# A change to a kernel

A Trainium2 kernel in raw Bass. Each change is traced through the code before it is run; then its result is given, and at the end why.

## The inputs

The reference program's inputs, by name, type and shape:

~~~text
x: float32 [6250, 128]
src: int32 [106250]
dst: int32 [106250]
edge_weight: float32 [106250]
edge_weight1: float32 [106250, 1]
L0_gnn_Wl: float32 [128, 128]
L0_gnn_bl: float32 [128]
L0_gnn_Wr: float32 [128, 128]
L0_gnn_br: float32 [128]
L0_gnn_We: float32 [1, 128]
L0_gnn_att: float32 [128]
L0_gnn_bias_out: float32 [128]
L0_gnn_bn_gamma: float32 [128]
L0_gnn_bn_beta: float32 [128]
L1_gnn_msg_w: float32 [256, 128]
L1_gnn_msg_b: float32 [128]
L1_gnn_msg_g: float32 [128]
L1_gnn_msg_beta: float32 [128]
L1_gnn_upd_w: float32 [256, 128]
L1_gnn_upd_b: float32 [128]
L1_gnn_upd_g: float32 [128]
L1_gnn_upd_beta: float32 [128]
L1_gnn_gate_w: float32 [128, 1]
L1_gnn_gate_b: float32 [1]
~~~

## The kernel

This version passes the check below. Parts that the changes do not touch are left out, as marked.

~~~python
from contextlib import ExitStack
import concourse.bass as bass
from concourse import mybir
F32 = mybir.dt.float32
I32 = mybir.dt.int32
I16 = mybir.dt.int16
BF16 = mybir.dt.bfloat16
ALU = mybir.AluOpType
ACT = mybir.ActivationFunctionType
AX_X = mybir.AxisListType.X
P = 128
N = 6250
D = 128
E = 106250
PP = 125
NT = 50
GT = 4
GROUPS = [(t, min(t + GT, NT)) for t in range(0, NT, GT)]
NG = len(GROUPS)
# ... lines 20 to 33 left out
W = 125
NC = NT + 2
WINDOWS = -(-N // W) + 1
U = 4
# ... lines 38 to 43 left out
def gnn_layers(nc, a, out):
    with ExitStack() as ctx:
        def sb(name, shape, dt=F32):
            return ctx.enter_context(nc.sbuf_tensor(name, shape, dt))
        def sem(name):
            return ctx.enter_context(nc.semaphore(name))
# ... lines 50 to 57 left out
        psum = ctx.enter_context(nc.psum_tensor("psum", [P, 8 * 512], F32))
# ... lines 59 to 61 left out
        node_x = sb("node_x", [PP, NT, D])
# ... lines 63 to 66 left out
        dst_rows = sb("dst_rows", [PP, NC, D])
# ... lines 68 to 75 left out
        eps_col = sb("eps_col", [P, 1])
# ... lines 77 to 91 left out
        upd_w = sb("upd_w", [P, D + 1])
        upd_m = sb("upd_m", [P, D])
        upd_b = sb("upd_b", [P, D])
        gate_b = sb("gate_b", [P, 1])
        upd_g = sb("upd_g", [P, D])
        upd_beta = sb("upd_beta", [P, D])
        wmean = sb("wmean", [P, 4])
        stats = sb("stats", [PP, NT, 6])
        ln_a = sb("ln_a", [PP, NT])
        ln_b = sb("ln_b", [PP, NT])
        rstd = sb("rstd", [PP, NT])
        nmr = sb("nmr", [PP, NT])
        gate = sb("gate", [PP, NT])
# ... lines 105 to 139 left out
        rows = sb("rows", [P, 3, GT, D])
        raw_f = rows[:, 0:2, :, :].rearrange("p u t f -> p u (t f)")
        at = [0]
        def take(cols):
            lo = at[0]
            at[0] += cols
            assert at[0] <= ROOM, at[0]
            return room[:, lo:at[0]]
        xg = take(U * CH).rearrange("p (u e) -> p u e", u=U)
        dstb = take(CH).bitcast(I16).rearrange("p (u e) -> p u e", u=2)
        oht = take(CH).bitcast(BF16).rearrange("p (u e) -> p u e", u=2)
        dws = take(3 * D).bitcast(BF16).rearrange("p (u s f) -> p u s f", u=2, s=3)
        dwin = take(2 * D).rearrange("p (u f) -> p u f", u=2)
        dres = take(D)
        both = at[0]
        nmask = take(CH).bitcast(BF16).rearrange("p (u e) -> p u e", u=2)
        neg_l = take(2 * CH).rearrange("p (u e) -> p u e", u=2)
        act_m = take(2 * BC).rearrange("p (u e) -> p u e", u=2)
        m_low = take(BC)
        prob_wt = take(2 * BC).rearrange("p (u e) -> p u e", u=2)
        prob = take(2 * BC).rearrange("p (u j w) -> p u j w", u=2, j=BT)
        at[0] = both
        pm = take(2 * T * P).rearrange("p (u t w) -> p u t w", u=2, t=T)
        hgs = take(2 * BC).rearrange("p (u e) -> p u e", u=2)
        sq = take(BC)
        xz = take(2 * BC).rearrange("p (u e) -> p u e", u=2)
        zr = take(4 * BC).rearrange("p (u e) -> p u e", u=4)
# ... lines 167 to 169 left out
        raw = take(4 * CH).bitcast(I32).rearrange("p (f e) -> p f e", f=4)
        dst_f = take(CH)
        ewl = take(CH)
        ewp = take(3 * CH // 2).bitcast(BF16).rearrange("p (s e) -> p s e", s=3)
        dperm = take(CH // 2).bitcast(I16)
        crow = take(2 * P).rearrange("p (q c) -> p q c", q=2)
        ends = take(NCH)
        zeros_c = take(NCH)
        first = take(NCH)
        hit = take(NCH)
        hit2 = take(NCH)
        cstat = take(2)
        cspan = take(4)
        cint = take(1).bitcast(I32)
        pf = take(2)
        pi = take(2).bitcast(I32)
        lcol = take(7)
        lint = take(1).bitcast(I32)
        lout = take(4).bitcast(I32)
# ... lines 189 to 194 stand in the diff
        def z_bank(g):
            return banks[2 + g % NZ][0:PP, :].rearrange("p (i f) -> p i f", i=GT)
        rows_ps = [psum[:, (2 + 2 * u) * 512:(4 + 2 * u) * 512].rearrange("p (i f) -> p i f", i=GT) for u in range(2)]
        s_dve = sem("s_dve")
        s_settled = sem("s_settled")
        s_init = sem("s_init")
        s_ident = sem("s_ident")
        s_iota = sem("s_iota")
# ... lines 203 to 206 left out
        s_wb = sem("s_wb")
# ... lines 208 to 227 left out
        s_stats = sem("s_stats")
        s_var = sem("s_var")
        s_sqrt = sem("s_sqrt")
        s_norm_scale = sem("s_norm_scale")
# ... lines 232 to 237 left out
        class Pairs:
# ... lines 239 to 241 left out
            def __init__(self, n):
# ... lines 243 to 247 left out
                self.win = sem(f"win{n}")
# ... lines 249 to 254 left out
                self.sum = sem(f"sum{n}")
# ... lines 256 to 276 left out
        class MessagePairs(Pairs):
            def __init__(self, n):
# ... lines 279 to 286 left out
                self.rstd = sem(f"rstd_{n}")
# ... lines 288 to 290 left out
        msg = MessagePairs(1)
# ... lines 292 to 295 left out
        s_bnst = sem("s_bnst")
        s_bn = sem("s_bn")
        s_bn_std = sem("s_bn_std")
        s_scale = sem("s_scale")
        s_ys = sem("s_ys")
        s_yb = sem("s_yb")
        s_x1 = sem("s_x1")
        s_mtr = sem("s_mtr")
# ... lines 304 to 315 stand in the diff
        s_fin = sem("s_fin")
        s_out = sem("s_out")
        block = ctx.enter_context(nc.Block())
        def ge(eng, s, v):
            if type(v) is not int or v > 0:
                eng.wait_ge(s, v)
        def settle(eng):
            eng.sem_inc(s_settled, 1)
# ... lines 324 to 332 left out
        def turns(s, k, u, ring, n, last):
            here = (k - u) * (n // ring) + n
            return here + (last + U) * (n // ring) if s.n else here
# ... lines 336 to 351 left out
        def all_pairs(eng, slot, last, tail):
            for k in range(U):
                slot(k, k, None)
            with eng.Fori(U, last, U) as k:
                for u in range(U):
                    slot(k + u, u, None)
            for u in range(U + tail):
                slot(last + u, u % U, u - U)
# ... lines 360 to 370 left out
        first_weights = [
            (w_lr[:, 0:D], a["L0_gnn_Wl"]), (w_lr[:, D:2 * D], a["L0_gnn_Wr"]),
            (b_lr[:, 0:D], row_of(a["L0_gnn_bl"]).to_broadcast([P, D])),
            (b_lr[:, D:2 * D], row_of(a["L0_gnn_br"]).to_broadcast([P, D])),
        ]
        other_weights = [
            (we_row[:, :], a["L0_gnn_We"].to_broadcast([P, D])),
# ... lines 378 to 381 left out
            (msg_b[:, D:2 * D], row_of(a["L1_gnn_msg_b"]).to_broadcast([P, D])),
            (msg_g[:, :], row_of(a["L1_gnn_msg_g"]).to_broadcast([P, D])),
            (msg_beta[:, :], row_of(a["L1_gnn_msg_beta"]).to_broadcast([P, D])),
            (upd_w[:, 0:D], a["L1_gnn_upd_w"][0:D, :]), (upd_m[:, :], a["L1_gnn_upd_w"][D:2 * D, :]),
            (upd_w[:, D:D + 1], a["L1_gnn_gate_w"]),
            (upd_b[:, :], row_of(a["L1_gnn_upd_b"]).to_broadcast([P, D])),
            (gate_b[:, :], row_of(a["L1_gnn_gate_b"]).to_broadcast([P, 1])),
            (upd_g[:, :], row_of(a["L1_gnn_upd_g"]).to_broadcast([P, D])),
            (upd_beta[:, :], row_of(a["L1_gnn_upd_beta"]).to_broadcast([P, D])),
        ]
        NWA, NWB = len(first_weights), len(other_weights)
        @block.sync
        def _(sp):
            sp.dma_start(rec[:, 0, 0:T].bitcast(I32), a["src"][0:CH].rearrange("(p t) -> p t", t=T)).then_inc(gat.rec[0], 16)
            for q in range(NQ):
                for p0, p1 in NODE_ROWS:
                    sp.dma_start(node_x[p0:p1, q * QT:(q + 1) * QT, :],
# ... lines 399 to 402 left out
            def store_rows(n, g):
                t0, t1 = GROUPS[g]
# ... lines 405 to 415 left out
            def load_dst(s, v, c):
                sp.dma_start(dstb[:, v, :], dst_perm[bass.ds(c, 1), :].to_broadcast([P, CH])).then_inc(s.dst[v], 16)
            def load_info(s, k, u):
                sp.dma_start(pair_info[:, u, :], pair_list[bass.ds(k, 1), :].to_broadcast([P, 4])).then_inc(s.dst[u % 2], 16)
# ... lines 420 to 461 left out
            last = pair_count(sp)
# ... lines 463 to 480 left out
            sp.wait_ge(gat.state, last + U)
            settle(sp)
            for k in range(3):
                load_rec(sp, msg, chunk_of(sp, k), k)
            first_destinations(msg)
            for g, (t0, t1) in enumerate(GROUPS):
                sp.wait_ge(s_x1, g + 1)
                for p0, p1 in NODE_ROWS:
                    sp.dma_start(node_cols(x1_rows, p0, p1, t0, t1), node_x[p0:p1, t0:t1, :]).then_inc(s_x1_out, 16)
            for g in range(NG):
                store_rows(1, g)
            feed(1, msg)
            for g, (t0, t1) in enumerate(GROUPS):
                sp.wait_ge(s_fin, g + 1)
                for p0, p1 in NODE_ROWS:
                    sp.dma_start(node_cols(out, p0, p1, t0, t1), node_x[p0:p1, t0:t1, :]).then_inc(s_out, 16)
            sp.wait_ge(s_out, NG * 32)
        @block.gpsimd
        def _(pool):
# ... lines 500 to 525 left out
            def gather_pair(n, s, k, u):
                pool.wait_ge(s.rec[u], turns(s, k, u, U, 16, last))
                table = (a["x"], x1_rows)[n] if type(k) is int and k == 0 else src_table[n]
                for b, (t0, t1) in enumerate(BLK):
                    if type(k) is not int or k >= U:
                        if n == 0:
                            pool.wait_ge(s.sum, nth(k - U, b + 1))
# ... lines 533 to 540 left out
            last = 0
# ... lines 542 to 550 left out
            for to, v in other_weights:
                pool.dma_start(to, v).then_inc(s_wb, 16)
# ... lines 553 to 559 left out
            done = 10 * GT * PP
# ... lines 561 to 565 left out
            last = pair_count(pool)
            tables_stored(0)
            def first_slot(k, u, end):
                if type(k) is not int or k > 0:
                    gather_pair(0, gat, k, u)
            all_pairs(pool, first_slot, last, 0)
            pool.wait_ge(s_x1_out, NG * 32)
            def second_slot(k, u, end):
                if type(k) is int and k == 1:
# ... lines 575 to 585 stand in the diff
            t0, t1 = GROUPS[g]
            pe.wait_ge(s_norm, n * NGX + g + 1)
            ge(pe, s_ht, n * NGX + g - 1 if g > 1 else 0)
            for t in range(t0, t1):
                i = nc.tensor.transpose(turn_ps[g % 2][:, t - t0, 0:PP], node_h[:, t, :], ident[0:PP, 0:PP])
            i.then_inc(s_tr, 1)
        def project(pe, n, g, weights):
            t0, t1 = GROUPS[g]
            pe.wait_ge(s_ht, n * NGX + g + 1)
            ge(pe, s_row, n * NGX + g - 1 if g > 1 else 0)
# ... lines 596 to 598 left out
        def spread_chunks(pe):
            pe.wait_ge(s_cstat, 1)
            for q in range(2):
                i = nc.tensor.matmul(banks[7][:, q * P:q * P + NCH], cstat[0:NCH, q:q + 1].to_broadcast([NCH, P]),
# ... lines 603 to 631 left out
        def _(pe):
# ... lines 633 to 636 left out
            last = pair_count(pe)
            m_bank, logit_bank, turn_bank = banks[0:2], banks[2:4], banks[4:6]
            sum_bank = [banks[6], banks[7]]
            def gat_message(k, u, b):
# ... lines 641 to 643 left out
                if b == 0:
                    pe.wait_ge(s.oh, k + 1)
                    pe.wait_ge(s.split, k + 1)
                    pe.wait_ge(s.ew[v], turns(s, k, v, 2, 16, last))
                ge(pe, s.act, nth(k, b) - 1)
# ... lines 649 to 653 left out
                pe.wait_ge(s.xg[u][b], turns(s, k, u, U, 16 * (t1 - t0), last))
# ... lines 655 to 659 left out
            def gat_logits(k, u, b):
# ... lines 661 to 664 left out
                ge(pe, s.negl, nth(k, b) - 1)
                nc.tensor.matmul(logit_bank[c][0:W, cols], natt[:, :], act_m[:, c, cols], start=True, stop=True).then_inc(s.logit, 1)
            def gat_prob_t(k, u, b):
# ... lines 668 to 670 left out
                ge(pe, s.prob, nth(k, b) - 1)
# ... lines 672 to 674 left out
            def gat_sums(k, u, b):
# ... lines 676 to 678 left out
                if b == 0:
                    ge(pe, s.state, k - 1)
# ... lines 681 to 683 left out
                i.then_inc(s.sum, 1)
# ... lines 685 to 703 left out
            all_pairs(pe, gat_slot, last, 2)
            def turn_att(g):
                t0, t1 = GROUPS[g]
                ge(pe, s_gelu, g - 1)
# ... lines 708 to 715 left out
            def turn_back(g):
                t0, t1 = GROUPS[g]
                pe.wait_ge(s_ys, g + 1)
                ge(pe, s_x1, g - 1)
# ... lines 720 to 722 left out
            pe.wait_ge(gat.state, last + U)
# ... lines 724 to 732 left out
            def msg_message(k, u, b):
                s, v = msg, u % 2
# ... lines 735 to 739 left out
                ge(pe, s.hg, nth(k - 1, b) + 1)
                ge(pe, s.sq, nth(k - 1, b) + 1)
                if type(k) is int and k == 0:
                    pe.wait_ge(s_row, raw_group(1, b) + 1)
                pe.wait_ge(s.xg[u][b], turns(s, k, u, U, 16 * (t1 - t0), last))
# ... lines 745 to 752 left out
            def msg_sums(k, u, b):
                s = msg
                t0, t1 = BLK[b]
                pe.wait_ge(s.zr, nth(k, b) + 1)
                if b == 0:
                    pe.wait_ge(s.pm, 2 * k + 2)
                    ge(pe, s.state, k - 1)
# ... lines 760 to 763 left out
                i.then_inc(s.sum, 1)
            def msg_slot(k, u, end):
                for b in range(NB):
                    if there(k, 0, end):
                        msg_message(k, u, b)
                    lagged(msg_sums, k, u, b, 3, end)
            def update_own(g):
                t0, t1 = GROUPS[g]
                pe.wait_ge(s_row, NGX + NG)
                ge(pe, s_zh, g - 1)
# ... lines 774 to 780 stand in the diff
                    raw_turn(pe, 1, RAW_TURN.index(g))
                if g in RAW_PROJECT:
                    raw_project(pe, 1, RAW_PROJECT.index(g), msg_wc)
            pe.wait_ge(s_zh, NG)
            all_pairs(pe, msg_slot, last, 1)
            def turn_msg(g):
                t0, t1 = GROUPS[g]
                ge(pe, s_mt, g - 1)
                for t in range(t0, t1):
                    i = nc.tensor.transpose(turn_ps[g % 2][:, t - t0, 0:PP], held[:, t, :], ident[0:PP, 0:PP])
# ... lines 791 to 797 stand in the diff
                t0, t1 = GROUPS[g]
                pe.wait_ge(s_mt, g + 1)
                for t in range(t0, t1):
                    i = nc.tensor.matmul(z_bank(g)[:, t - t0, :], mt[:, g % 2, t - t0, 0:PP], upd_m[:, :],
                                         start=False, stop=(t == t1 - 1), skip_group_check=True)
                i.then_inc(s_u, 1)
            for g in (2, 3):
                own_in_bank(g)
            pe.wait_ge(msg.hg, nth(last + U, 0))
            pe.wait_ge(msg.sq, nth(last + U, 0))
            for g in (0, 1):
                own_in_bank(g)
            pe.wait_ge(msg.state, last + U)
            turn_msg(0)
            turn_msg(1)
            for g in (4, 5):
                own_in_bank(g)
            for g in range(NG):
                if 0 < g < NG - 1:
                    turn_msg(g + 1)
                if g >= NZ:
# ... lines 819 to 825 stand in the diff
        def raw_part(n):
# ... lines 827 to 833 stand in the diff
        @block.scalar
        def _(act):
            for to, v in first_weights:
                act.dma_start(to, v).then_inc(s_wa, 16)
            act.wait_ge(s_padded, 1)
            load_field(act, 1)
            def deviations(n, h):
                t0, t1 = PARTS[n][h]
                act.wait_ge(s_var, PART0[n] + h + 1)
                nc.scalar.activation(ln_b[:, t0:t1], ln_a[:, t0:t1], ACT.Sqrt, bias=eps_col[0:PP, :]).then_inc(s_sqrt, 1)
            def features(n, g):
                t0, t1 = GROUPS[g]
                act.wait_ge(s_tr, n * NGX + g + 1)
                nc.scalar.activation(feat_h[:, t0:t1, :], turn_ps[g % 2][:, 0:t1 - t0, 0:PP], ACT.Relu).then_inc(s_ht, 1)
            def norm_rows(n, g):
                t0, t1 = GROUPS[g]
                act.wait_ge(s_norm_scale, PART0[n] + part_of(n, g) + 1)
                for t in range(t0, t1):
                    i = nc.scalar.activation(node_h[:, t, :], node_x[:, t, :], ACT.Relu, bias=nmr[:, t:t + 1],
                                             scale=rstd[:, t:t + 1])
                i.then_inc(s_norm, 1)
            def weights_part(h):
# ... lines 856 to 862 left out
                nc.scalar.activation(ewp[0:NCH + 1, h, :].rearrange("c (t p) -> c t p", t=T), v, ACT.Copy).then_inc(s_ewp, 1)
            def destinations():
                act.wait_ge(s_dstf, 1)
                nc.scalar.activation(dperm[0:NCH + 1, :].rearrange("c (t p) -> c t p", t=T),
                                     dst_f[0:NCH + 1, :].rearrange("c (p t) -> c t p", t=T), ACT.Copy).then_inc(s_dperm, 1)
            def tables_of(n):
                deviations(n, 0)
# ... lines 870 to 872 left out
                if n == 1:
                    deviations(n, 1)
                for g in range(NG):
                    features(n, g)
                    if n == 0 and g + 2 < NG and part_of(0, g + 2) > part_of(0, g + 1):
                        deviations(n, part_of(0, g + 2))
                    if ahead <= g + 2 < NG:
                        norm_rows(n, g + 2)
            def raw_deviations(n):
                act.wait_ge(s_var, raw_part(n) + 1)
                nc.scalar.activation(raw_b[:, :], raw_a[:, :], ACT.Sqrt, bias=eps_col[:, :]).then_inc(s_sqrt, 1)
            def raw_norm(n, b):
                act.wait_ge(s_norm_scale, raw_part(n) + 1)
                for t in range(*BLK[b]):
                    rows_t = xg[:, 0, t * P:(t + 1) * P]
                    i = nc.scalar.activation(rows_t, rows_t, ACT.Identity, bias=raw_nmr[:, t:t + 1], scale=raw_rstd[:, t:t + 1])
                i.then_inc(s_norm, 1)
            def raw_features(n, b):
# ... lines 891 to 894 left out
                nc.scalar.activation(raw_f[:, b % 2, cols], raw_bank[b][:, cols], ACT.Relu).then_inc(s_ht, 1)
# ... lines 896 to 911 left out
            last = pair_count(act)
# ... lines 913 to 917 left out
            def split_high(s, k, u):
                v = u % 2
                act.wait_ge(s.win, k + 1)
                ge(act, s.m, nth(k - 2, NB))
                nc.scalar.activation(dws[0:W, v, 0, :], dwin[0:W, v, :], ACT.Copy).then_inc(s.hi, 1)
            def split_mid(s, k, u):
                act.wait_ge(s.res, k + 1)
                nc.scalar.activation(dws[0:W, u % 2, 1, :], dres[0:W, :], ACT.Copy).then_inc(s.mid, 1)
            def gat_low(k, u, b):
# ... lines 927 to 931 left out
                nc.scalar.activation(m_low[:, cols], m_bank[b % 2][:, cols], ACT.Copy, scale=SLOPE).then_inc(s.low, 1)
            def gat_exp(k, u, b):
# ... lines 934 to 936 left out
                ge(act, s.ptt, nth(k, b) - 1)
                if b == 0:
                    ge(act, s.state, k - 1)
                nc.scalar.activation(prob_wt[0:W, b % 2, 0:(t1 - t0) * P], neg_l[0:W, u % 2, t0 * P:t1 * P], ACT.Exp,
                                     bias=nloc[0:W, u:u + 1], scale=-1.0, accum_out=dens[0:W, u % 2, b:b + 1]).then_inc(s.pt, 1)
            def gat_prob(k, u, b):
# ... lines 943 to 946 left out
                ge(act, s.sum, nth(k, b) - 1)
                nc.scalar.activation(prob[:, c, 0:n, 0:W], turn_bank[c].rearrange("p (j w) -> p j w", w=P)[:, 0:n, 0:W],
                                     ACT.Copy).then_inc(s.prob, 1)
            def gat_shift(k, u):
                s = gat
                act.wait_ge(s.sh, k + 1)
                ge(act, s.state, k)
# ... lines 954 to 968 left out
            all_pairs(act, gat_slot, last, 2)
            def gelu(g):
                t0, t1 = GROUPS[g]
                act.wait_ge(s_yt, g + 1)
                nc.scalar.activation(feat_y[:, t0:t1, :], turn_ps[g % 2][:, 0:t1 - t0, 0:PP], ACT.Gelu,
                                     bias=gat_bias[:, :]).then_inc(s_gelu, 1)
# ... lines 975 to 977 left out
            nc.scalar.activation(bn_s[:, 0:1], bn_mv[:, 1:2], ACT.Sqrt, bias=eps_col[:, :]).then_inc(s_bn_std, 1)
            act.wait_ge(s_scale, 2)
            for g, (t0, t1) in enumerate(GROUPS):
                nc.scalar.activation(feat_y[:, t0:t1, :], feat_y[:, t0:t1, :], ACT.Identity,
                                     bias=bn_s[:, 3:4], scale=bn_s[:, 2:3]).then_inc(s_ys, 1)
            tables_of(1)
            msg_bank = banks[0:4]
            def msg_squares(k, u, b):
                s, c = msg, b % 2
                t0, t1 = BLK[b]
                act.wait_ge(s.hg, nth(k, b) + 1)
                ge(act, s.z, nth(k, b) - 1)
                for j in range(t1 - t0):
                    i = nc.scalar.activation(sq[:, j * P:(j + 1) * P], msg_bank[b][:, j * P:(j + 1) * P], ACT.Square, accum_out=var_e[:, c, j:j + 1])
                i.then_inc(s.sq, 1)
                act.wait_ge(s.sq, nth(k, b) + 1)
                nc.scalar.activation(std_e[:, c, 0:t1 - t0], var_e[:, c, 0:t1 - t0], ACT.Sqrt, bias=eps_col[:, :],
                                     scale=1.0 / D).then_inc(s.std, 1)
            def msg_relu(k, u, b):
                s = msg
# ... lines 998 to 1000 left out
                ge(act, s.sum, nth(k - 1, b) + 1)
                nc.scalar.activation(zr[:, b, cols], xz[:, b % 2, cols], ACT.Relu).then_inc(s.zr, 1)
            def msg_slot(k, u, end):
                for b in range(NB):
# ... lines 1005 to 1007 left out
                    if b == 1 and there(k, -1, end):
                        split_high(msg, k + 1, (u + 1) % U)
                    if b == 2 and there(k, -1, end):
                        split_mid(msg, k + 1, (u + 1) % U)
            def gate_of(g):
                t0, t1 = GROUPS[g]
                act.wait_ge(s_u, g + 1)
                nc.scalar.activation(gate[:, t0:t1], rows_ps[g % 2][0:PP, 0:t1 - t0, D], ACT.Sigmoid,
                                     bias=gate_b[0:PP, :]).then_inc(s_gate, 1)
            raw_deviations(1)
            for g in range(NG):
                gate_of(g)
                if g in RAW_NORM:
                    raw_norm(1, RAW_NORM.index(g))
                if g in RAW_FEATURES:
                    raw_features(1, RAW_FEATURES.index(g))
            split_high(msg, 0, 0)
            split_mid(msg, 0, 0)
            all_pairs(act, msg_slot, last, 1)
            def msg_features(g):
                t0, t1 = GROUPS[g]
# ... lines 1029 to 1063 stand in the diff
            def link(i):
                chain[0] += 1
                i.then_inc(s_dve, 1)
                dve.wait_ge(s_dve, chain[0])
            def layer_norm_scale(n, h):
                t0, t1 = PARTS[n][h]
                dve.wait_ge(s_stats, STAT0[n] + t1)
                me, mo = stats[:, t0:t1, 1], stats[:, t0:t1, 4]
                ve, vo = stats[:, t0:t1, 2], stats[:, t0:t1, 5]
                la, lb, nm, rs = ln_a[:, t0:t1], ln_b[:, t0:t1], nmr[:, t0:t1], rstd[:, t0:t1]
                dve.tensor_tensor(la, ve, vo, ALU.add)
                link(dve.tensor_tensor(lb, me, mo, ALU.subtract))
                link(dve.tensor_tensor(lb, lb, lb, ALU.mult))
                link(dve.scalar_tensor_tensor(out=la, in0=lb, scalar=D / 4.0, in1=la, op0=ALU.mult, op1=ALU.add))
                link(dve.tensor_scalar(la, la, 1.0 / D, None, ALU.mult))
                dve.tensor_tensor(nm, me, mo, ALU.add)
                dve.drain().then_inc(s_var, 1)
                dve.wait_ge(s_sqrt, PART0[n] + h + 1)
                link(dve.reciprocal(rs, lb))
                dve.scalar_tensor_tensor(out=nm, in0=nm, scalar=-0.5, in1=rs, op0=ALU.mult, op1=ALU.mult).then_inc(s_norm_scale, 1)
            def row_stats(rows_of, t):
                dve.bn_stats(stats[:, t, :], rows_of[:, t, :]).then_inc(s_stats, 1)
            def add_bias(n, g, bias):
                t0, t1 = GROUPS[g]
                nt = t1 - t0
# ... lines 1089 to 1091 left out
                ge(dve, s_src_out[g % 3], 32 * (n * SLOT_GROUPS[g % 3] + g // 3))
                for h, to in enumerate((rows[0:PP, g % 3, 0:nt, :], dst_rows[:, t0:t1, :])):
                    f = slice(h * D, (h + 1) * D)
                    i = dve.tensor_tensor(to, rows_ps[g % 2][0:PP, 0:nt, f],
                                          bias[0:PP, f].unsqueeze(1).to_broadcast([PP, nt, D]), ALU.add)
                i.then_inc(s_row, 1)
            def raw_scale(n, s):
                for b, (t0, t1) in enumerate(BLK):
                    dve.wait_ge(s.xg[0][b], turns(s, 0, 0, U, 16 * (t1 - t0), last))
                    for t in range(t0, t1):
                        dve.bn_stats(raw_stats[:, t, :], xg[:, 0, t * P:(t + 1) * P]).then_inc(s_stats, 1)
                dve.wait_ge(s_stats, STAT0[n] + NT + T)
                me, mo, ve, vo = (raw_stats[:, :, i] for i in (1, 4, 2, 5))
                dve.tensor_tensor(raw_a[:, :], ve, vo, ALU.add)
                link(dve.tensor_tensor(raw_b[:, :], me, mo, ALU.subtract))
# ... lines 1107 to 1110 left out
                dve.drain().then_inc(s_var, 1)
                dve.wait_ge(s_sqrt, raw_part(n) + 1)
                link(dve.reciprocal(raw_rstd[:, :], raw_b[:, :]))
                dve.scalar_tensor_tensor(out=raw_nmr[:, :], in0=raw_nmr[:, :], scalar=-0.5, in1=raw_rstd[:, :], op0=ALU.mult,
                                         op1=ALU.mult).then_inc(s_norm_scale, 1)
            def raw_rows(n, b, bias):
                t0, t1 = BLK[b]
                nt = t1 - t0
                dve.wait_ge(s_proj, raw_group(n, b) + 1)
                dve.tensor_tensor(xg[:, 0, t0 * P:t1 * P].rearrange("p (j f) -> p j f", f=D),
                                  raw_bank[b][:, 0:nt * P].rearrange("p (j f) -> p j f", f=D),
                                  bias[:, 0:D].unsqueeze(1).to_broadcast([P, nt, D]), ALU.add).then_inc(s_row, 1)
            def tables(n, bias, between):
                for g in range(NG):
                    if g in between:
                        between[g]()
                    add_bias(n, g, bias)
# ... lines 1128 to 1131 left out
            dve.drain().then_inc(s_padded, 1)
            dve.memset(eps_col[:, :], EPS)
            dve.memset(msg_b[:, 0:D], 0.0)
            dve.memset(dst_rows[:, NT:NC, :], 0.0)
# ... lines 1136 to 1139 left out
            def x_stats(q):
                dve.wait_ge(s_x[q], 32)
                for t in range(q * QT, (q + 1) * QT):
                    row_stats(node_x, t)
            def opening():
                for q in range(2):
                    x_stats(q)
                    layer_norm_scale(0, q)
                x_stats(2)
            def later_columns():
                x_stats(4)
                layer_norm_scale(0, 2)
            def chunk_spans():
                dve.wait_ge(s_dstf, 1)
                dve.tensor_reduce(cstat[0:NCH, 0:1], dst_f[0:NCH, 0:REST_E], AX_X, ALU.min)
                dve.tensor_reduce(cspan[0:FULL_CH, 3:4], dst_f[0:FULL_CH, REST_E:CH], AX_X, ALU.min)
# ... lines 1156 to 1158 left out
            def chunk_windows():
# ... lines 1160 to 1170 left out
                link(dve.tensor_tensor(q_, q_, t_, ALU.subtract))
                dve.tensor_scalar(cstat[0:NCH, 1:2], q_, 1.0, None, ALU.add).then_inc(s_cstat, 1)
            def count_pairs():
# ... lines 1174 to 1176 left out
                link(dve.tensor_tensor(first, ends, crow[:, 1, 0:NCH], ALU.subtract))
# ... lines 1178 to 1182 left out
                link(dve.tensor_scalar(counts[:, 0:1], pi[0:1, 0:1], 2 * U, None, ALU.subtract))
# ... lines 1184 to 1186 left out
                dve.drain().then_inc(s_counts, 1)
                dve.wait_ge(s_iota, 4)
            def rest_of_weights(h):
# ... lines 1190 to 1194 left out
                if h == 0:
                    dve.tensor_tensor(left, ew, ewp[0:NCH + 1, 0, :].rearrange("c (t p) -> c t p", t=T), ALU.subtract).then_inc(s_ewp, 1)
                else:
                    dve.tensor_tensor(ewp[0:NCH + 1, 2, :], ewl[0:NCH + 1, :], ewp[0:NCH + 1, 1, :], ALU.subtract).then_inc(s_ewp, 1)
            def edge_row_parts():
                dve.wait_ge(s_wb, NWB * 16)
                link(dve.tensor_copy(we_part[:, 0, :], we_row[:, :]))
                link(dve.tensor_tensor(we_row[:, :], we_row[:, :], we_part[:, 0, :], ALU.subtract))
                link(dve.tensor_copy(we_part[:, 1, :], we_row[:, :]))
                dve.tensor_tensor(we_part[:, 2, :], we_row[:, :], we_part[:, 1, :], ALU.subtract).then_inc(s_we, 1)
            LIST_STEPS = 12
            def list_block(kb):
# ... lines 1207 to 1211 left out
                ge(dve, s_blk, kb * 2)
                step(dve.tensor_scalar(hit, ends, k_col[:, :], None, ALU.is_le, ALU.add, accum_out=lcol[:, 0:1]))
                step(dve.scalar_tensor_tensor(out=hit2, in0=iota_c[:, :], scalar=lcol[:, 0:1], in1=first, op0=ALU.is_equal,
                                              op1=ALU.mult, accum_out=lcol[:, 1:2]))
# ... lines 1216 to 1227 left out
                step(dve.tensor_tensor(turn, turn, off, ALU.subtract))
                ge(dve, s_list, kb * 16)
# ... lines 1230 to 1236 left out
                dve.drain().then_inc(s_blk3, 1)
            last = 0
# ... lines 1239 to 1244 left out
            last = pair_count(dve)
            with dve.Fori(1, blocks, 1) as kb:
                list_block(kb)
            dve.wait_ge(s_wb, NWB * 16)
            link(dve.memset(natt[:, :], -1.0))
            dve.tensor_scalar(natt[:, :], natt[:, :], att_col[:, :], None, ALU.mult).then_inc(s_natt, 1)
            dve.tensor_reduce(wmean[:, 0:2], msg_w[:, :, :], AX_X, ALU.add)
            link(dve.tensor_reduce(wmean[:, 2:3], msg_b[:, D:2 * D], AX_X, ALU.add))
            link(dve.tensor_scalar(wmean[:, 0:3], wmean[:, 0:3], 1.0 / D, None, ALU.mult))
            for h in range(2):
# ... lines 1255 to 1260 stand in the diff
            dve.wait_ge(s_rec, 6 * 16)
            dve.wait_ge(s_dpout, 32)
            dve.wait_ge(s_ews, 32)
            dve.wait_ge(s_list, blocks * 16)
            settle(dve)
            def lagged(stage, k, u, b, lag, end):
                back = -((b - lag) // NB)
                if there(k, back, end):
# ... lines 1269 to 1279 left out
            def nodes_of(s, k, u):
                v = u % 2
                base, left = (pair_info[:, u, i:i + 1].bitcast(F32) for i in (2, 3))
                dve.wait_ge(s.dst[v], turns(s, k, v, 2, 32, last))
# ... lines 1284 to 1291 left out
            def pick_rows(s, k, u, start):
                v = u % 2
                rows_of = [dst_rows[:, bass.ds(start + j, 1), :].rearrange("p a f -> p (a f)") for j in range(2)]
# ... lines 1295 to 1297 left out
                dve.scalar_tensor_tensor(out=dwin[0:W, v, :], in0=rows_of[0], scalar=side[0:W, u, 0:1], in1=dfar[0:W, :],
                                         op0=ALU.mult, op1=ALU.add).then_inc(s.win, 1)
            def one_hot(s, k, u):
                v = u % 2
                dve.wait_ge(s.id, k + 1)
                ge(dve, s.m, nth(k - 2, NB))
                if s is gat:
                    dve.tensor_scalar(oht[0:W, v, :], dstb[0:W, v, :], node_id[0:W, v:v + 1], None, ALU.is_equal, ALU.add,
                                      accum_out=cloc[0:W, u:u + 1]).then_inc(s.oh, 1)
# ... lines 1307 to 1314 left out
            def split_rest(s, k, u):
                v = u % 2
                dve.wait_ge(s.hi, k + 1)
                ge(dve, s.split, k)
                dve.tensor_tensor(dres[0:W, :], dwin[0:W, v, :], dws[0:W, v, 0, :], ALU.subtract).then_inc(s.res, 1)
            def split_low(s, k, u):
                v = u % 2
                dve.wait_ge(s.mid, k + 1)
                dve.tensor_tensor(dws[0:W, v, 2, :], dres[0:W, :], dws[0:W, v, 1, :], ALU.subtract).then_inc(s.split, 1)
            def gat_leaky(k, u, b):
# ... lines 1325 to 1328 left out
                ge(dve, s.logit, nth(k, b) - 1)
                dve.tensor_tensor(act_m[:, c, cols], m_bank[c][:, cols], m_low[:, cols], ALU.max).then_inc(s.act, 1)
            def gat_max(k, u, b):
# ... lines 1332 to 1335 left out
                ge(dve, s.pt, nth(k - 2, b) + 1)
# ... lines 1337 to 1340 left out
                if b == NB - 1:
                    dve.wait_ge(s.negl, nth(k, NB))
                    ge(dve, s.state, k - 3)
                    dve.tensor_reduce(nloc[0:W, u:u + 1], nlocs[0:W, v, :], AX_X, ALU.min).then_inc(s.nloc, 1)
            def gat_merge(k, u, start):
                s, at = gat, bass.ds(start, 2)
                dve.wait_ge(s.nloc, k + 1)
                ge(dve, s.esh, k)
# ... lines 1349 to 1356 left out
                dve.tensor_tensor(shift[0:W, 2:4], newmax[0:W, :], nloc2[0:W, :], ALU.subtract).then_inc(s.sh, 1)
# ... lines 1358 to 1362 left out
            def gat_add(k, u, start):
                s, v, at = gat, u % 2, bass.ds(start, 2)
                dve.wait_ge(s.sum, nth(k, NB))
                dve.tensor_reduce(den[0:W, v:v + 1], dens[0:W, v, :], AX_X, ALU.add).then_inc(s.den, 1)
# ... lines 1367 to 1382 left out
                dve.drain().then_inc(s.state, 1)
# ... lines 1384 to 1425 left out
            dve.wait_ge(gat.state, last + U)
# ... lines 1427 to 1443 left out
            dve.tensor_tensor(bn_s[:, 3:4], bn_beta[:, :], bn_s[:, 1:2], ALU.subtract).then_inc(s_scale, 1)
# ... lines 1445 to 1467 left out
            def own_part(g):
                t0, t1 = GROUPS[g]
                nt = t1 - t0
                dve.wait_ge(s_gate, g + 1)
                dve.tensor_scalar(rest[:, t0:t1], gate[:, t0:t1], -1.0, 1.0, ALU.mult, ALU.add).then_inc(s_rest, 1)
                dve.wait_ge(s_rest, g + 1)
                dve.scalar_tensor_tensor(out=node_h[:, t0:t1, :], in0=node_h[:, t0:t1, :], scalar=0.0,
                                         in1=rest[:, t0:t1].unsqueeze(2).to_broadcast([PP, nt, D]), op0=ALU.max,
                                         op1=ALU.mult).then_inc(s_held, 1)
                dve.wait_ge(s_held, 2 * g + 1)
                dve.tensor_tensor(node_x[:, t0:t1, :], node_x[:, t0:t1, :], node_h[:, t0:t1, :], ALU.add).then_inc(s_held, 1)
                dve.wait_ge(s_held, 2 * g + 2)
                dve.tensor_tensor(node_h[:, t0:t1, :], rows_ps[g % 2][0:PP, 0:nt, 0:D],
                                  upd_b[0:PP, :].unsqueeze(1).to_broadcast([PP, nt, D]), ALU.add).then_inc(s_zh, 1)
            dve.wait_ge(s_x1_out, NG * 32)
            for g in range(NG):
                own_part(g)
                if g in RAW_ROWS:
                    raw_rows(1, RAW_ROWS.index(g), msg_b)
            msg_bank = banks[0:4]
            def msg_nodes(k, u):
                s, v = msg, u % 2
# ... lines 1490 to 1495 left out
            def msg_prob(k, u, h):
                s, v = msg, u % 2
                dve.wait_ge(s.free, k + 1)
                dve.wait_ge(s.rec[u], turns(s, k, u, U, 16, last))
                ge(dve, s.sum, nth(k - 2, 2 * h + 2))
# ... lines 1501 to 1504 left out
            def msg_scale(k, u, b):
                s, c = msg, b % 2
                t0, t1 = BLK[b]
                nt = t1 - t0
                dve.wait_ge(s.m, nth(k, b) + 1)
                ge(dve, s.z, nth(k, b) - 1)
                dve.tensor_tensor(hgs[:, c, 0:nt * P].rearrange("p (j f) -> p j f", f=D),
                                  msg_bank[b][:, 0:nt * P].rearrange("p (j f) -> p j f", f=D),
                                  msg_g[:, :].unsqueeze(1).to_broadcast([P, nt, D]), ALU.mult).then_inc(s.hg, 1)
            def msg_norm(k, u, b):
                s, c = msg, b % 2
                t0, t1 = BLK[b]
                nt = t1 - t0
                dve.wait_ge(s.std, nth(k, b) + 1)
                dve.reciprocal(rstd_e[:, c, 0:nt], std_e[:, c, 0:nt]).then_inc(s.rstd, 1)
                dve.wait_ge(s.rstd, nth(k, b) + 1)
                dve.wait_ge(s.hg, nth(k, b) + 1)
                ge(dve, s.zr, nth(k, b) - 1)
                for j in range(nt):
# ... lines 1524 to 1526 left out
            def msg_add(k, u, start):
                s, v = msg, u % 2
                dve.tensor_tensor(fac2[0:W, :], factor[:, bass.ds(start, 2)], side[0:W, u, :], ALU.mult).then_inc(s.fac, 1)
                dve.wait_ge(s.sum, nth(k, NB))
                ge(dve, s.state, k)
# ... lines 1532 to 1538 left out
            def msg_slot(k, u, end):
                nxt, now = (u + 1) % U, (u - 1) % U
                for b in range(NB):
# ... lines 1542 to 1544 left out
                    if there(k, -1, end):
                        if b == 0:
                            nodes_of(msg, k + 1, nxt)
                            pick_rows(msg, k + 1, nxt, start_of(nxt))
                        if b == 1:
                            one_hot(msg, k + 1, nxt)
                            msg_nodes(k + 1, nxt)
                        if b == 2:
                            split_rest(msg, k + 1, nxt)
                            msg_prob(k + 1, nxt, 0)
                        if b == 3:
                            split_low(msg, k + 1, nxt)
# ... lines 1557 to 1559 left out
            nodes_of(msg, 0, 0)
            pick_rows(msg, 0, 0, start_of(0))
            msg_nodes(0, 0)
            split_rest(msg, 0, 0)
            one_hot(msg, 0, 0)
            split_low(msg, 0, 0)
            msg_prob(0, 0, 0)
            msg_prob(0, 0, 1)
            dve.wait_ge(s_u, NG)
# ... lines 1569 to 1613 stand in the diff
        "L1_gnn_msg_b", "L1_gnn_msg_g", "L1_gnn_msg_beta", "L1_gnn_upd_w", "L1_gnn_upd_b", "L1_gnn_upd_g",
        "L1_gnn_upd_beta", "L1_gnn_gate_w", "L1_gnn_gate_b"]
def kernel(**inputs):
    import numpy as _np
    import concourse.bacc as _bacc
    from concourse import mybir as _mybir
    from concourse.bass_utils import run_bass_kernel_spmd as _run
    nc = _bacc.Bacc("TRN2", target_bir_lowering=False, num_devices=1)
    arrays, args = {}, {}
# ... lines 1623 to 1630 left out
~~~

## The check

Each version is built for the chip and then run in the instruction-level simulator with its race detector on. The run must end, and the outputs must be finite and agree with the reference within bounds. A version can fail by a data race, a semaphore race, a deadlock, NaN or inf, wrong values, a read of memory that it has not written, or a refusal by the build. The simulator fills memory that was never written with NaN and refuses most reads of bytes that still belong to an earlier tile.

## Change 1, to the kernel above

~~~diff
--- before.py
+++ after.py
@@ -189,6 +189,7 @@
         at[0] = dense
         msum = take(NT * D).rearrange("p (t f) -> p t f", f=D)
         mt = take(2 * GT * P).rearrange("p (u i f) -> p u i f", u=2, i=GT)
+        sqz = take(D)
         feat_y = feat_h
         turn_ps = [banks[u].rearrange("p (i f) -> p i f", i=GT) for u in range(2)]
         NZ = 6
@@ -304,12 +305,16 @@
         s_mt = sem("s_mt")
         s_u = sem("s_u")
         s_gate = sem("s_gate")
-        s_un = sem("s_un")
-        s_ug = sem("s_ug")
-        s_ub = sem("s_ub")
-        s_ur = sem("s_ur")
-        s_urp = sem("s_urp")
-        RELU_POOL = (1, 3, 5, 7, 9)
+        s_updc = sem("s_updc")
+        s_zq = sem("s_zq")
+        s_zg = sem("s_zg")
+        s_gb_pool = sem("s_gb_pool")
+        s_gb_act = sem("s_gb_act")
+        s_zs = sem("s_zs")
+        s_zb = sem("s_zb")
+        GB_ACT = (10, 11, 12)
+        GB_POOL = tuple(g for g in range(NG) if g not in GB_ACT)
+        gb = dst_rows
         s_rest = sem("s_rest")
         s_held = sem("s_held")
         s_zh = sem("s_zh")
@@ -575,11 +580,12 @@
                     tables_stored(1)
                 gather_pair(1, msg, k, u)
             all_pairs(pool, second_slot, last, 0)
-            for g in RELU_POOL:
-                pool.wait_ge(s_ub, g + 1)
+            pool.wait_ge(s_gate, NG)
+            pool.wait_ge(msg.win, last + U)
+            for g in GB_POOL:
                 for t in range(*GROUPS[g]):
-                    i = pool.tensor_scalar(msum[0:PP, t, :], msum[0:PP, t, :], gate[:, t:t + 1], 0.0, ALU.mult, ALU.max)
-                i.then_inc(s_urp, 1)
+                    i = pool.tensor_scalar(gb[:, t, :], upd_beta[0:PP, :], gate[:, t:t + 1], None, ALU.mult)
+                i.then_inc(s_gb_pool, 1)
         def piece_of(t1):
             return next(q for q, piece in enumerate(PIECES) if t1 <= piece[1])
         def turn_rows(pe, n, g):
@@ -774,7 +780,7 @@
                 for t in range(t0, t1):
                     i = nc.tensor.matmul(rows_ps[g % 2][0:PP, t - t0, 0:D + 1], feat_h[:, t, :], upd_w[:, :], start=True, stop=True)
                 i.then_inc(s_u, 1)
-            pe.wait_ge(s_wb, NWB * 16)
+            pe.wait_ge(s_updc, 1)
             for g in range(NG):
                 update_own(g)
                 if g in RAW_TURN:
@@ -791,7 +797,8 @@
                 i.then_inc(s_mtr, 1)
             def own_in_bank(g):
                 t0, t1 = GROUPS[g]
-                ge(pe, s_un, g - NZ + 1)
+                ge(pe, s_zq, g - NZ + 1)
+                ge(pe, s_zg, g - NZ + 1)
                 nc.tensor.matmul(z_bank(g)[:, 0:t1 - t0, :], ident[0:PP, 0:PP], node_h[:, t0:t1, :], start=True, stop=False,
                                  skip_group_check=True)
             def update(g):
@@ -819,7 +826,7 @@
                     own_in_bank(g)
                 update(g)
         HALVES = [(0, 2 * QT), (2 * QT, NT)]
-        OUT_PARTS = [(0, 3), (3, 6), (6, 9), (9, NG)]
+        OUT_PARTS = [(0, 2), (2, 5), (5, 8), (8, 11), (11, NG)]
         PARTS = [[(0, QT), (QT, 2 * QT), (2 * QT, NT)], HALVES, [(GROUPS[g0][0], GROUPS[g1 - 1][1]) for g0, g1 in OUT_PARTS]]
         PART0 = [0, len(PARTS[0]) + 1, len(PARTS[0]) + len(PARTS[1]) + 2]
         STAT0 = [0, NT + T, 2 * (NT + T)]
@@ -827,7 +834,6 @@
             return PART0[n] + len(PARTS[n])
         def part_of(n, g):
             return next(h for h, (t0, t1) in enumerate(PARTS[n]) if GROUPS[g][1] <= t1)
-        RELU_ACT = 11
         def t_end(g):
             return GROUPS[g][1]
         FIRST = next(g for g in range(NG) if GROUPS[g][1] == HALVES[0][1]) + 1
@@ -1029,35 +1035,34 @@
                 act.wait_ge(s_mtr, g + 1)
                 ge(act, s_u, NG + g - 1 if g > 1 else 0)
                 nc.scalar.activation(mt[:, g % 2, 0:t1 - t0, 0:PP], turn_ps[g % 2][:, 0:t1 - t0, 0:PP], ACT.Copy).then_inc(s_mt, 1)
-            def norm_out(g):
-                t0, t1 = GROUPS[g]
-                act.wait_ge(s_norm_scale, PART0[2] + part_of(2, g) + 1)
+            def offsets(g):
+                for t in range(*GROUPS[g]):
+                    i = nc.scalar.activation(gb[:, t, :], upd_beta[0:PP, :], ACT.Copy, scale=gate[:, t:t + 1])
+                i.then_inc(s_gb_act, 1)
+            def squares_out(g):
+                t0, t1 = GROUPS[g]
+                act.wait_ge(s_u, NG + g + 1)
                 for t in range(t0, t1):
-                    i = nc.scalar.activation(msum[0:PP, t, :], z_bank(g)[:, t - t0, :], ACT.Identity, bias=nmr[:, t:t + 1],
-                                             scale=rstd[:, t:t + 1])
-                i.then_inc(s_un, 1)
-            def relu_out(g):
-                t0, t1 = GROUPS[g]
-                act.wait_ge(s_ub, g + 1)
-                for t in range(t0, t1):
-                    i = nc.scalar.activation(msum[0:PP, t, :], msum[0:PP, t, :], ACT.Relu, scale=gate[:, t:t + 1])
-                i.then_inc(s_ur, 1)
-            DEV_AT = (1, 0, 1)
-            for g in range(NZ):
+                    i = nc.scalar.activation(sqz[0:PP, :], z_bank(g)[:, t - t0, :], ACT.Square, accum_out=ln_a[:, t:t + 1])
+                i.then_inc(s_zq, 1)
+            def deviations_out(p):
+                g0, g1 = OUT_PARTS[p]
+                t0, t1 = GROUPS[g0][0], GROUPS[g1 - 1][1]
+                act.wait_ge(s_zq, g1)
+                nc.scalar.activation(ln_b[:, t0:t1], ln_a[:, t0:t1], ACT.Sqrt, bias=eps_col[0:PP, :],
+                                     scale=1.0 / D).then_inc(s_sqrt, 1)
+            act.wait_ge(msg.win, last + U)
+            for g in GB_ACT:
+                offsets(g)
+            AHEAD = 2
+            for g in range(AHEAD):
                 msg_features(g)
-            deviations(2, 0)
             for p, (g0, g1) in enumerate(OUT_PARTS):
                 for g in range(g0, g1):
-                    if 0 <= g - 3 < RELU_ACT and g - 3 not in RELU_POOL:
-                        relu_out(g - 3)
-                    norm_out(g)
-                    if g + NZ < NG:
-                        msg_features(g + NZ)
-                    if p + 1 < len(OUT_PARTS) and g == g0 + DEV_AT[p]:
-                        deviations(2, p + 1)
-            for g in range(NG - 3, RELU_ACT):
-                if g not in RELU_POOL:
-                    relu_out(g)
+                    if g + AHEAD < NG:
+                        msg_features(g + AHEAD)
+                    squares_out(g)
+                deviations_out(p)
         @block.vector
         def _(dve):
             chain = [0]
@@ -1255,6 +1260,13 @@
                 link(dve.tensor_scalar(msg_wc[:, h * D:(h + 1) * D], msg_w[:, h, :], wmean[:, h:h + 1], None, ALU.subtract))
             link(dve.tensor_scalar(msg_b[:, D:2 * D], msg_b[:, D:2 * D], wmean[:, 2:3], None, ALU.subtract))
             dve.drain().then_inc(s_centred, 1)
+            for i, w in enumerate((upd_w[:, 0:D], upd_m[:, :], upd_b[:, :])):
+                k = dve.tensor_reduce(wmean[:, i:i + 1], w, AX_X, ALU.add)
+            link(k)
+            link(dve.tensor_scalar(wmean[:, 0:3], wmean[:, 0:3], 1.0 / D, None, ALU.mult))
+            for i, w in enumerate((upd_w[:, 0:D], upd_m[:, :], upd_b[:, :])):
+                link(dve.tensor_scalar(w, w, wmean[:, i:i + 1], None, ALU.subtract))
+            dve.drain().then_inc(s_updc, 1)
             rest_of_weights(1)
             for b in range(NB):
                 raw_rows(0, b, b_lr)
@@ -1569,45 +1581,47 @@
             dve.memset(feat_room[:, :], 0.0).then_inc(s_zero, 1)
             dve.wait_ge(s_zero, 3)
             all_pairs(dve, msg_slot, last, 1)
-            def out_stats(g):
-                t0, t1 = GROUPS[g]
+            def weighted(g):
+                t0, t1 = GROUPS[g]
+                nt = t1 - t0
                 dve.wait_ge(s_u, NG + g + 1)
+                dve.tensor_tensor(msum[0:PP, t0:t1, :], z_bank(g)[:, 0:nt, :],
+                                  upd_g[0:PP, :].unsqueeze(1).to_broadcast([PP, nt, D]), ALU.mult).then_inc(s_zg, 1)
+            def scales_out(p):
+                g0, g1 = OUT_PARTS[p]
+                t0, t1 = GROUPS[g0][0], GROUPS[g1 - 1][1]
+                dve.wait_ge(s_sqrt, PART0[2] + p + 1)
+                link(dve.reciprocal(rstd[:, t0:t1], ln_b[:, t0:t1]))
+                dve.tensor_tensor(nmr[:, t0:t1], rstd[:, t0:t1], gate[:, t0:t1], ALU.mult).then_inc(s_zs, 1)
+            def gated(g):
+                t0, t1 = GROUPS[g]
+                dve.wait_ge(s_zg, g + 1)
+                dve.wait_ge(s_zs, part_of(2, g) + 1)
+                if g in GB_ACT:
+                    dve.wait_ge(s_gb_act, GB_ACT.index(g) + 1)
+                else:
+                    dve.wait_ge(s_gb_pool, GB_POOL.index(g) + 1)
                 for t in range(t0, t1):
-                    dve.bn_stats(stats[:, t, :], z_bank(g)[:, t - t0, :]).then_inc(s_stats, 1)
-                if part_of(2, g) < part_of(2, min(g + 1, NG - 1)) or g == NG - 1:
-                    layer_norm_scale(2, part_of(2, g))
-            def finish(g):
-                t0, t1 = GROUPS[g]
-                nt = t1 - t0
-                rows_g = msum[0:PP, t0:t1, :]
-                dve.wait_ge(s_un, g + 1)
-                dve.tensor_tensor(rows_g, rows_g, upd_g[0:PP, :].unsqueeze(1).to_broadcast([PP, nt, D]), ALU.mult).then_inc(s_ug, 1)
-                dve.wait_ge(s_ug, g + 1)
-                dve.tensor_tensor(rows_g, rows_g, upd_beta[0:PP, :].unsqueeze(1).to_broadcast([PP, nt, D]), ALU.add).then_inc(s_ub, 1)
-            def add_rows(g):
-                t0, t1 = GROUPS[g]
-                rows_g = msum[0:PP, t0:t1, :]
-                if g < RELU_ACT:
-                    if g in RELU_POOL:
-                        dve.wait_ge(s_urp, RELU_POOL.index(g) + 1)
-                    else:
-                        dve.wait_ge(s_ur, g + 1 - sum(p < g for p in RELU_POOL))
-                    dve.tensor_tensor(node_x[:, t0:t1, :], node_x[:, t0:t1, :], rows_g, ALU.add).then_inc(s_fin, 1)
-                else:
-                    dve.wait_ge(s_ub, g + 1)
-                    for t in range(t0, t1):
-                        i = dve.scalar_tensor_tensor(out=msum[0:PP, t, :], in0=msum[0:PP, t, :], scalar=gate[:, t:t + 1],
-                                                     in1=node_x[:, t, :], op0=ALU.mult, op1=ALU.add)
-                    i.then_inc(s_held, 1)
-                    dve.wait_ge(s_held, 2 * NG + g - RELU_ACT + 1)
-                    dve.tensor_tensor(node_x[:, t0:t1, :], node_x[:, t0:t1, :], rows_g, ALU.max).then_inc(s_fin, 1)
-            for g in range(NG + NZ + 3):
-                if 0 <= g - NZ - 3:
-                    add_rows(g - NZ - 3)
-                if 0 <= g - NZ < NG:
-                    finish(g - NZ)
-                if g < NG:
-                    out_stats(g)
+                    i = dve.scalar_tensor_tensor(out=msum[0:PP, t, :], in0=msum[0:PP, t, :], scalar=nmr[:, t:t + 1],
+                                                 in1=gb[:, t, :], op0=ALU.mult, op1=ALU.add)
+                i.then_inc(s_zb, 1)
+            def added(g):
+                t0, t1 = GROUPS[g]
+                dve.wait_ge(s_zb, g + 1)
+                dve.scalar_tensor_tensor(out=node_x[:, t0:t1, :], in0=msum[0:PP, t0:t1, :], scalar=0.0, in1=node_x[:, t0:t1, :],
+                                         op0=ALU.max, op1=ALU.add).then_inc(s_fin, 1)
+            for g in range(*OUT_PARTS[0]):
+                weighted(g)
+            for p, (g0, g1) in enumerate(OUT_PARTS):
+                if p + 1 < len(OUT_PARTS):
+                    for g in range(*OUT_PARTS[p + 1]):
+                        weighted(g)
+                scales_out(p)
+                for g in range(g0, g1):
+                    gated(g)
+                    if g > 0:
+                        added(g - 1)
+            added(NG - 1)
     return None
 _INS = ["x", "src", "dst", "edge_weight", "edge_weight1", "L0_gnn_Wl", "L0_gnn_bl", "L0_gnn_Wr", "L0_gnn_br",
         "L0_gnn_We", "L0_gnn_att", "L0_gnn_bias_out", "L0_gnn_bn_gamma", "L0_gnn_bn_beta", "L1_gnn_msg_w",
~~~

### Trace

1. Hunks in order.
- `sqz = take(D)`: 128 more columns after `msum` and `mt`.
- Semaphores: `s_un`, `s_ug`, `s_ub`, `s_ur`, `s_urp` go; `s_updc`, `s_zq`, `s_zg`, `s_gb_pool`, `s_gb_act`, `s_zs`, `s_zb` come; `gb = dst_rows`.
- Pool: the relu work becomes `gb = upd_beta * gate` for ten groups.
- PE: `s_wb` becomes `s_updc`; `own_in_bank` waits on `s_zq` and `s_zg` in place of `s_un`.
- `OUT_PARTS`: four parts become five; `RELU_ACT` goes.
- ACT: `norm_out`/`relu_out` are replaced by `offsets`, `squares_out`, `deviations_out`; `msg_features` runs 2 ahead.
- DVE: `upd_w[:, 0:D]`, `upd_m`, `upd_b` are centred; `weighted`, `scales_out`, `gated`, `added` replace the statistics tail.

2. Is the arithmetic the same? Each row of `upd_w[:, 0:D]` and `upd_m`, and the bias row, loses its mean over features, so z has zero mean over f. The variance is then sum(z²)/D, which `scale=1.0 / D` with the `eps_col` bias gives. The result `max(z*g*(rstd*gate) + beta*gate, 0)` equals `gate*relu(...)` because a sigmoid is positive. The gate column `upd_w[:, D:D+1]` is left alone. Values agree.

3. Are the centred weights ready? DVE has already passed `dve.wait_ge(s_wb, NWB * 16)`. The last reduce is linked, every later step is linked, and the drain raises `s_updc`. `wmean` is rewritten only after the linked `msg_wc` and `msg_b` steps read it. PE reads `upd_w` after `pe.wait_ge(s_updc, 1)`, which also carries the weight DMAs. `upd_b` is read later on DVE, after the link. This closes.

4. Can `gb` overwrite rows of `dst_rows` still in use? The printed reader is `pick_rows`, which ends in `.then_inc(s.win, 1)`. For `msg` it runs once before the loop and then for k+1 in each slot where `there(k, -1, end)` holds, giving last+U increments. Pool and ACT both wait `msg.win >= last + U`. The semaphore is `win1`, apart from layer 0's. The last instruction also consumes `dfar`, so both row reads are over. Closed by `pool.wait_ge(msg.win, last + U)` and its ACT twin.

5. `gate` and `upd_beta` on Pool: `pool.wait_ge(s_gate, NG)` covers the first, and by s_gate ← s_u ← s_updc ← s_wb the second. Both operands are in SBUF, so Pool may read them. On ACT, Copy with a `[PP,1]` scale is an ordinary ACTIVATE operand.

6. Semaphore counts. `PART0[2]` = 3+2+2 = 7, and `s_sqrt` has had 3+1 in layer 0 and 2+1 in layer 1, that is 7, so `scales_out(p)` waits for exactly the p-th new square root. `s_zs` reaches p+1 for `part_of(2, g) + 1`. Pool groups 0 to 9 give `s_gb_pool` 1 to 10; groups 10 to 12 give `s_gb_act` 1 to 3. `s_held` is now used only up to 2*NG in `own_part`. The removed semaphores have no printed wait left.

7. Deadlock? ACT: features 0, 1, 2, squares 0, features 3, squares 1, square root 0. Features 2 needs `s_mtr` 3, issued by PE at g=1 after update(0), which needs only `s_mt` 1. DVE: weighted 0 to 4, then `scales_out(0)`; weighted(4) needs features 4, which ACT reaches without any DVE result. Middle: `own_in_bank(8)` needs `s_zq` 3 and `s_zg` 3, both earlier work. Last: weighted(12) needs `own_in_bank(12)`, so `s_zq` 7 and `s_zg` 7, and DVE has by then weighted up to 11. No cycle appears.

8. Bank reuse against PE: the readers of `z_bank(g-6)` are `squares_out(g-6)` and `weighted(g-6)`. `own_in_bank` waits for both, so PE does not write under a reader.

9. Do the two readers themselves meet? ACT: `act.wait_ge(s_u, NG + g + 1)`, then Square from `z_bank(g)[:, t - t0, :]`. DVE: `dve.wait_ge(s_u, NG + g + 1)`, then `tensor_tensor(..., z_bank(g)[:, 0:nt, :], ...)`. For g=0 both wait for `s_u` 14 and both read bank 2, partitions 0 to 124. ACT does not wait on `s_zg` before the read; DVE does not wait on `s_zq`. The Trainium skill's PSUM page states that any two engines on one bank and quadrant at once raise `PSUM_COLLISION`, reads against reads included, with wrong data for the readers.

10. Could timing or another chain separate them? For g=0 ACT has `msg_features(2)` in front of `squares_out(0)`, which needs `s_mtr` 3 and `s_u` 14; DVE may start at 14. That is only a likely offset, not an order. At g=1, 2 and on, no semaphore goes from one read to the other either. Another printed case, `msg_squares`, has `act.wait_ge(s.hg, nth(k, b) + 1)` though it reads `msg_bank` and not `hgs`; that wait does order the DVE read of the bank before the ACT read. The old tail had the order too: `norm_out` followed `s_norm_scale`, raised after `bn_stats`. The change drops it, so the suspicion stands.

11. `sqz[0:PP, :]` is written by every Square of `squares_out`, within a group back to back on ACT, with no wait between. ACT is a strict FIFO, and nothing reads `sqz`; whether two such unwaited writes count as a race the Trainium skill does not say. `msg_squares` uses separate columns per j and waits on `s.sq` before reuse. A second, weaker suspicion of the same kind.

12. Where `sqz` lies: it is first written after `s_u` 14, which PE raises after `msg.state >= last + U`, so older users of the room are done. `ROOM` is in left-out lines; growth is 512 bytes. `ln_a` is read by the square root after `s_zq >= g1`; `rstd` is linked; `msum` passes `s_zg`, then `s_zb`. All close.

13. Weighing: values, counts, bank reuse and `gb` hold. The fault is the unordered ACT and DVE reads of one z bank in all thirteen groups, with the repeated `sqz` write behind it. The forecast is a PSUM bank conflict; the remaining doubt is whether the check reports two reads.

Verdict before the run: it fails with a data race (chance of passing: 33 in 100).

### Result

The version failed with a data race.

~~~text
PsumBankConflict: PSUM bank conflict (core 0): Activation READ(psum) and the earlier DVE READ(psum) both use PSUM bank 2, partitions 0-31, and nothing orders them: the earlier instruction is DVE instruction #6146 and engine Activation is only synchronized with DVE instructions through #6145.
Prior Instruction I-11942 : DVE TensorTensor wait:S[s_u]>=14 out=[dt.float32@room_set:[[19340, 125], [1, 512]]] in=[dt.float32@psum_set+1024:[[4096, 125], [1, 512]], dt.float32@upd_g_set:[[128, 125], [0, 4], [1, 128]]] op=AluOpType.mult  update:S[s_zg]++1
Current Instruction I-7443 : ACT Activation wait:S[s_u]>=14 out=[dt.float32@room_set+7424:[[19340, 125], [1, 128]], dt.float32@ln_a_set:[[50, 125], [1, 1]]] in=[dt.float32@psum_set+1024:[[4096, 125], [1, 128]], 0, 1, 0] func=ActivationFunctionType.Square 
~~~

## Trying a fix

Step 9 found this: Activation I-7443 (`Square`) and DVE I-11942 (`weighted(0)`) both wait only for `s_u` 14 and read bank 2. ACT must wait for `s_zg` g + 1. The repeated `sqz` write of step 11 gets separate columns and a wait.

~~~diff
--- before.py
+++ after.py
@@ -190,5 +190,5 @@
         msum = take(NT * D).rearrange("p (t f) -> p t f", f=D)
         mt = take(2 * GT * P).rearrange("p (u i f) -> p u i f", u=2, i=GT)
-        sqz = take(D)
+        sqz = take(GT * D)
         feat_y = feat_h
         turn_ps = [banks[u].rearrange("p (i f) -> p i f", i=GT) for u in range(2)]
@@ -1043,6 +1043,9 @@
                 t0, t1 = GROUPS[g]
                 act.wait_ge(s_u, NG + g + 1)
+                act.wait_ge(s_zg, g + 1)
+                ge(act, s_zq, g)
                 for t in range(t0, t1):
-                    i = nc.scalar.activation(sqz[0:PP, :], z_bank(g)[:, t - t0, :], ACT.Square, accum_out=ln_a[:, t:t + 1])
+                    i = nc.scalar.activation(sqz[0:PP, (t - t0) * D:(t - t0 + 1) * D], z_bank(g)[:, t - t0, :], ACT.Square,
+                                             accum_out=ln_a[:, t:t + 1])
                 i.then_inc(s_zq, 1)
             def deviations_out(p):
~~~

Each `weighted(g)` read now completes before the squares of that bank. No cycle appears: `scales_out(p)` follows the `weighted` calls of parts p and p + 1, and `weighted(4)` needs features 4, which need only `s_zg` 2. `sqz` ends at column 7424 + 512 = 7936, inside the printed row of 19340. What remains is a fault later in the tail that the conflict hid, perhaps an older user of the room in left-out lines. Chance of passing: 84 in 100.

The patched version passed the check.

The run confirms the order on the z banks; the patched version was not run on a chip. The patch cures the fault and gives up the overlap of the two reads. No run tested the `sqz` hunk alone, so its need is unproven. Features 4 "need only `s_zg` 2" is false: `msg_features(4)` also waits for `s_mtr` 5 and `s_u` 16. The `s_zg` wait in `own_in_bank` is now implied by `s_zq`.

## Why change 1 failed

The rule is in the Trainium skill's PSUM page: two engines may not be in one bank and quadrant at once, reads included. The old tail was ordered: `norm_out` waited on `s_norm_scale`, raised after `bn_stats`. A chip would be harmed if the reads overlap: that page measures `PSUM_COLLISION`, status 1004, and wrong data for colliding readers, ScalarE against VectorE reads included.

The trace in hindsight. The forecast was right, and for the reported cause. Steps 9 and 10 decided it and hold. The result settles the doubt left in step 13: two reads are reported. It does not settle step 11, the repeated write of `sqz[0:PP, :]`, since the first run stopped at the bank conflict and the patched version changed that write together with the missing order. Step 4 rested partly on left-out lines of `pick_rows`. Step 12 left `ROOM` open for the same reason; the build accepted the patched version's 512 columns of `sqz`.

To carry over. When a change lets ScalarE and VectorE both access one PSUM bank and quadrant, reads included, look for a semaphore, or a chain of them, from one access's completion to the other's start. A shared wait on the matmul orders each reader behind the write, not the readers against each other.
